# A change to a kernel

A Trainium2 kernel in raw Bass. Each change is traced through the code before it is run; then its result is given, and at the end why.

## The inputs

From the reference program:

~~~python
kernel_name = 'mk_prb_d1_jaxref_r4_c3cc49'
_drawn_inputs = setup_inputs
def setup_inputs(seed: int=0):
    np.random.seed(seed)
    _w = jnp.asarray
    def _L0_attn_setup():
        import jax, jax.numpy as jnp
        import numpy as np
        N_HEAD = 16
        N_EMBED = 512
        N_BLOCK = 512
        THETA = 10000.0
        def _rope_cos_sin(n_head, head_dim):
            freqs = THETA ** (-(jnp.arange(0, head_dim, 2, dtype=jnp.float32) / head_dim))
            t = jnp.arange(n_head, dtype=jnp.float32)
            ang = jnp.outer(t, freqs)
            return (jnp.cos(ang)[None, :, None, :], jnp.sin(ang)[None, :, None, :])
        def _apply_rope(x, cos, sin):
            B, H, T, hd = x.shape
            xp = x.reshape(B, H, T, hd // 2, 2)
            a, b = (xp[..., 0], xp[..., 1])
            out = jnp.stack([a * cos - b * sin, a * sin + b * cos], axis=-1)
            return out.reshape(B, H, T, hd)
        key = jax.random.key(seed)
        ks = jax.random.split(key, 5)
        E = N_EMBED
        x = jax.random.normal(ks[0], (2, 512, E), dtype=jnp.float32)
        s = 1.0 / np.sqrt(E)
        w_attn = jax.random.normal(ks[1], (E, 3 * E), dtype=jnp.float32) * s
        b_attn = jnp.zeros((3 * E,), dtype=jnp.float32)
        w_proj = jax.random.normal(ks[2], (E, E), dtype=jnp.float32) * s
        b_proj = jnp.zeros((E,), dtype=jnp.float32)
        return {'x': x, 'w_attn': w_attn, 'b_attn': b_attn, 'w_proj': w_proj, 'b_proj': b_proj}
    _L0_attn_in = _L0_attn_setup()
    def _L0_ffn_setup():
        import jax, jax.numpy as jnp
        import numpy as np
        TOP_K = 2
        key = jax.random.key(seed)
        k1, k2, k3, k4 = jax.random.split(key, 4)
        B, S, H, I, E = (2, 256, 512, 352, 8)
        hidden_states = jax.random.normal(k1, (B, S, H), dtype=jnp.float32)
        gate_w = jax.random.normal(k2, (E, H), dtype=jnp.float32) * (1.0 / np.sqrt(H))
        w1 = jax.random.normal(k3, (E, 2 * I, H), dtype=jnp.float32) * (1.0 / np.sqrt(H))
        w2 = jax.random.normal(k4, (E, H, I), dtype=jnp.float32) * (1.0 / np.sqrt(I))
        return {'hidden_states': hidden_states, 'gate_w': gate_w, 'w1': w1, 'w2': w2}
    _L0_ffn_in = _L0_ffn_setup()
    _d = {'L0_attn_x': _L0_attn_in['x'], 'L0_attn_w_attn': _L0_attn_in['w_attn'], 'L0_attn_b_attn': _L0_attn_in['b_attn'], 'L0_attn_w_proj': _L0_attn_in['w_proj'], 'L0_attn_b_proj': _L0_attn_in['b_proj'], 'L0_ffn_gate_w': _L0_ffn_in['gate_w'], 'L0_ffn_w1': _L0_ffn_in['w1'], 'L0_ffn_w2': _L0_ffn_in['w2']}
    _x0 = _d['L0_attn_x']
    _d['L0_attn_x'] = jax.random.normal(jax.random.fold_in(jax.random.key(seed), 1), (2, 1024, 512), dtype=_x0.dtype)
    del _x0
    return _d
def setup_inputs(seed=0):
    import zlib
    import numpy as np
    out = dict(_drawn_inputs(seed))
    spreads = {'L0_attn_b_attn': (0.0, 0.8), 'L0_attn_b_proj': (0.0, 0.1)}
    factors = {}
    for name, (base, spread) in spreads.items():
        noise = np.random.default_rng([zlib.crc32(name.encode()), seed]).standard_normal(out[name].shape)
        drawn = base * np.exp(spread * noise) if base else spread * noise
        out[name] = jnp.asarray(drawn.astype(out[name].dtype))
    for name, factor in factors.items():
        out[name] = (out[name] * factor).astype(out[name].dtype)
    return out
~~~

## The kernel

This version passes the check below. Parts that the changes do not touch are left out, as marked.

~~~python
import concourse.bass as bass
from concourse import mybir
from contextlib import ExitStack
F32 = mybir.dt.float32
F32R = mybir.dt.float32r
BF16 = mybir.dt.bfloat16
U32 = mybir.dt.uint32
I32 = mybir.dt.int32
ALU = mybir.AluOpType
ACT = mybir.ActivationFunctionType
AX = mybir.AxisListType
P = 128
B, S, D = 2, 1024, 512
T = B * S
H, HD = 16, 32
DK = D // P
CH = 512
NCH = T // CH
TPC = CH // P
NT = T // P
E, I, TOPK = 8, 352, 2
HG = P // HD
NG = H // HG
QK_TILES = 2 * NG
# ... lines 25 to 29 left out
def as_f32(ap):
    return ap.bitcast(F32)
class Memory:
    def __init__(self, nc, ctx):
        self.nc, self.ctx = nc, ctx
    def sbuf(self, name, shape, dtype):
        return self.ctx.enter_context(self.nc.sbuf_tensor(name, shape, dtype))
    def psum(self, name, shape, dtype=F32):
        return self.ctx.enter_context(self.nc.psum_tensor(name, shape, dtype))
    def sem(self, name):
        return self.ctx.enter_context(self.nc.semaphore(name))
def project_qkv(nc, keep, scratch, x, w_attn, bias_qk, bias_qk_pair, bias_v, gate_t, rope_cos, rope_sin,
                rope_cos_col, rope_sin_col):
    ctx = ExitStack()
    with ctx:
# ... lines 45 to 50 left out
        turned = m.sbuf("turned", [P, DK, D], F32)
# ... lines 52 to 73 left out
        xn = m.sbuf("xn", [P, TPC, D], F32)
        ident, logits = m.sbuf("ident", [P, P], F32), keep["logits"]
        RING = 6
        banks = [m.psum(f"bank{i}", [P, CH]) for i in range(RING)]
        USES = DK + 1 + TPC + QK_TILES + 1
# ... lines 79 to 93 left out
        pool_chain = m.sem("pool_chain")
# ... lines 95 to 116 left out
        def _(sp):
# ... lines 118 to 124 left out
            with sp.Fori(0, NCH) as c:
                sp.wait_ge(xn_done, (c + 1) * TPC)
                sp.dma_start(xn_view[bass.ds(c, 1)].rearrange("c p a d -> (c p) a d"), xn[:]).then_inc(xn_stored, 16)
                for a in range(TPC):
                    sp.wait_ge(v_ready, c * TPC + (a + 1))
                    sp.dma_start(v_view[:, bass.ds(c * TPC + a, 1), :], st_v[:, a:a + 1, :]).then_inc(v_free[a], 16)
                for i in range(QK_TILES):
                    sp.wait_ge(st_ready, c * QK_TILES + (i + 1))
                    sp.dma_start(qk_hi_view[i, :, bass.ds(c * CH, CH)], as_f32(st_hi[:, i % STG, :])).then_inc(st_free[i % STG], 16)
                    sp.dma_start(qk_lo_view[i, :, bass.ds(c * CH, CH)], as_f32(st_lo[:, i % STG, :])).then_inc(st_free[i % STG], 16)
# ... lines 135 to 141 left out
        def _(pool):
            nc.gpsimd.memset(ident[:], 0.0).then_inc(pool_chain, 1)
            pool.wait_ge(pool_chain, 1)
# ... lines 145 to 150 left out
            for i, (lo, hi) in enumerate(parts[1:]):
                w = w_raw[:, :, lo:hi]
                pair = w.rearrange("p k (n two) -> p k n two", two=2)
# ... lines 154 to 159 left out
                last.then_inc(pool_chain, 1)
                done += 1
                pool.wait_ge(pool_chain, done)
                for k in range(DK):
                    last = nc.gpsimd.tensor_tensor(w[:, k, :], w[:, k, :], cos_row[:], ALU.mult)
                last.then_inc(pool_chain, 1)
                done += 1
                pool.wait_ge(pool_chain, done)
                nc.gpsimd.tensor_tensor(w, w, turned[:], ALU.add).then_inc(pool_chain, 1)
                done += 1
                pool.wait_ge(pool_chain, done)
                nc.gpsimd.tensor_copy(w_hi[:, :, lo:hi], w).then_inc(pool_chain, 1)
                done += 1
                pool.wait_ge(pool_chain, done)
                nc.gpsimd.tensor_tensor(w_lo[:, :, lo:hi], w, as_f32(w_hi[:, :, lo:hi]), ALU.subtract).then_inc(wqk_done, 1)
            for c in range(1, NCH):
                pool.wait_ge(rstd_done, 2)
                pool.wait_ge(bank_full, (c - 1) * USES + DK)
                pool.wait_ge(xn_stored, c * 16)
                for a in range(TPC):
                    t = c * TPC + a
                    nc.gpsimd.tensor_scalar(xn[:, a, :], x_raw[:, t, :], mean_var[:, t, 0:1], rstd[:, t:t + 1],
                                            ALU.subtract, ALU.mult).then_inc(xn_done, 1)
        @block.scalar
        def _(act):
# ... lines 185 to 192 left out
            for i in (1, 0, 2):
                lo, hi = parts[i]
                act.dma_start(w_raw[:, :, lo:hi], w_view[:, :, lo:hi]).then_inc(w_in[i], 16)
# ... lines 196 to 199 left out
            nc.scalar.copy(gate_hi[:], gate_raw[:]).then_inc(whi_done, 1)
# ... lines 201 to 210 left out
            nc.scalar.copy(w_hi[:, :, 2 * D:3 * D], w_raw[:, :, 2 * D:3 * D]).then_inc(whi_done, 1)
            act.wait_ge(bias_done, 1)
            with act.Fori(0, NCH) as c:
                for k in range(DK):
                    act.wait_ge(bank_full, c * USES + (k + 1))
                    nc.scalar.copy(xt_hi[:, k, :], banks[k % RING][:]).then_inc(hi_done, 1)
                for i in range(QK_TILES):
                    u = U_QK + i
                    act.wait_ge(bank_full, c * USES + (u + 1))
# ... lines 220 to 223 left out
        def _(dve):
            n = [0]
            def link(ins):
                n[0] += 1
                ins.then_inc(chain, 1)
                dve.wait_ge(chain, n[0])
            def invert(lo, hi, number):
                r, v, t = rstd[:, lo:hi], mean_var[:, lo:hi, 1], newton[:, lo:hi]
                dve.wait_ge(root_done, number)
# ... lines 233 to 237 left out
                dve.wait_ge(rstd_done, number)
# ... lines 239 to 255 left out
            nc.vector.tensor_tensor(gate_lo[:], gate_raw[:], as_f32(gate_hi[:]), ALU.subtract).then_inc(wlo_done, 1)
            dve.wait_ge(whi_done, 2)
            nc.vector.tensor_tensor(w_lo[:, :, 2 * D:3 * D], w_raw[:, :, 2 * D:3 * D], as_f32(w_hi[:, :, 2 * D:3 * D]),
                                    ALU.subtract).then_inc(wlo_done, 1)
# ... lines 260 to 264 left out
            with dve.Fori(0, NCH) as c:
                HI = DK + QK_TILES
                for k in range(DK):
                    dve.wait_ge(hi_done, c * HI + (k + 1))
                    nc.vector.tensor_tensor(xt_lo[:, k, :], banks[k % RING][:], as_f32(xt_hi[:, k, :]),
                                            ALU.subtract).then_inc(bank_free, 1)
                u = U_GATE
                dve.wait_ge(bank_full, c * USES + (u + 1))
                nc.vector.tensor_copy(logits_t[0:E, :], banks[u % RING][0:E, :]).then_inc(bank_free, 1)
                for a in range(TPC):
                    u = U_V + a
                    dve.wait_ge(bank_full, c * USES + (u + 1))
                    dve.wait_ge(v_free[a], (c + 1) * 16)
                    nc.vector.tensor_tensor(st_v[:, a, :], banks[u % RING][:], bias_v_row[:], ALU.add).then_inc(v_ready, 1)
                for i in range(QK_TILES):
                    u = U_QK + i
                    dve.wait_ge(hi_done, c * HI + (DK + i + 1))
                    nc.vector.scalar_tensor_tensor(st_lo[:, i % STG, :], banks[u % RING][:], bias_rot[:, i:i + 1],
                                                   as_f32(st_hi[:, i % STG, :]), ALU.add, ALU.subtract).then_inc(st_ready, 1)
                u = U_LT
                dve.wait_ge(bank_full, c * USES + (u + 1))
                nc.vector.tensor_copy(logits[:, bass.ds(c * TPC, TPC), :],
                                      banks[u % RING][:].rearrange("p (a q) -> p a q", q=P)[:, :, 0:E]).then_inc(bank_free, 1)
        @block.tensor
        def _(pe):
# ... lines 290 to 292 left out
            def claim(c, u):
                if u >= RING:
                    sem, per, number = reads[u - RING]
                    pe.wait_ge(sem, c * per + number + (sem is bank_free))
                else:
                    pe.wait_ge(bank_free, c * (DK + 2) + 1)
# ... lines 299 to 306 left out
            with pe.Fori(0, NCH) as c:
# ... lines 308 to 324 left out
                for i in range(QK_TILES):
                    u = U_QK + i
                    if i % NG == 0:
                        pe.wait_ge(wqk_done, i // NG + 1)
# ... lines 329 to 338 left out
def route(nc, keep, scratch):
    ctx = ExitStack()
    with ctx:
# ... lines 342 to 346 left out
        before = m.sbuf("before", [P, P], BF16)
# ... lines 348 to 364 left out
        place = m.sbuf("place", [P, NT, E], F32)
# ... lines 366 to 371 left out
        consts, pool_chain = m.sem("consts_r"), m.sem("pool_chain_r")
        chain, shift_done, exp_done = m.sem("chain_r"), m.sem("shift_done_r"), m.sem("exp_done_r")
# ... lines 374 to 376 left out
        def _(pool):
            nc.gpsimd.iota(iota_e[:], pattern=[[1, E]], base=0, channel_multiplier=0,
                           allow_small_or_imprecise_dtypes=True).then_inc(consts, 1)
            nc.gpsimd.iota(iota_rows[:], pattern=[[P, NT]], base=0, channel_multiplier=0,
                           allow_small_or_imprecise_dtypes=True).then_inc(consts, 1)
            nc.gpsimd.iota(iota_tile[:], pattern=[[1, SLOT_TILES]], base=0, channel_multiplier=0,
                           allow_small_or_imprecise_dtypes=True).then_inc(consts, 1)
            pool.wait_ge(consts, 3)
            nc.gpsimd.memset(ones[:], 1.0).then_inc(consts, 1)
            nc.gpsimd.memset(before[:], 0.0).then_inc(pool_chain, 1)
            pool.wait_ge(pool_chain, 1)
            nc.gpsimd.affine_select(out=before[:], in_=before[:], compare_op=ALU.is_ge, fill=1.0, base=0,
                                    pattern=[[-1, P]], channel_multiplier=1).then_inc(consts, 1)
        @block.scalar
        def _(act):
            act.wait_ge(shift_done, 1)
            nc.scalar.activation(expd[:], shifted[:], ACT.Exp).then_inc(exp_done, 1)
        @block.tensor
        def _(pe):
            pe.wait_ge(consts, 5)
            pe.wait_ge(both_done, 1)
            rows = both[:].rearrange("p a e -> p (a e)")
            nc.tensor.matmul(rank_ps[:, 0:NT * E], before[:], rows, start=True, stop=True).then_inc(counted, 1)
            nc.tensor.matmul(total_ps[:, 0:NT * E], ones[:], rows, start=True, stop=True).then_inc(counted, 1)
        @block.vector
        def _(dve):
            n = [0]
            def link(ins):
                n[0] += 1
                ins.then_inc(chain, 1)
# ... lines 407 to 411 left out
            V.tensor_tensor(shifted[:], logits[:], per_tile(top1[:]), ALU.subtract).then_inc(shift_done, 1)
            dve.wait_ge(exp_done, 1)
# ... lines 414 to 423 left out
            dve.wait_ge(consts, 5)
# ... lines 425 to 452 left out
            V.tensor_copy(keep["slot"][:], slot_f[:])
# ... lines 454 to 458 left out
def experts(nc, keep, scratch, x, w_proj, b_proj, w1_t, w2_t):
    ctx = ExitStack()
    with ctx:
# ... lines 462 to 467 left out
        ident = m.sbuf("ident3", [P, P], F32)
        RES = 4
        res = m.sbuf("res", [P, RES, D], F32)
        rows = m.sbuf("rows", [P, 2, D], F32)
# ... lines 472 to 478 left out
        down = [m.psum(f"down{r}", [P, CH]) for r in range(2)]
        ident_done, pool_chain = m.sem("ident3_done"), m.sem("pool_chain3")
# ... lines 481 to 484 left out
        biased, proj_full, res_done = m.sem("biased"), m.sem("proj_full"), m.sem("res_done")
        rows_in = [m.sem(f"rows_in{r}") for r in range(2)]
        y_out = [m.sem(f"y_out{r}") for r in range(2)]
        turned, turned_read = m.sem("rows_turned"), m.sem("rows_t_done")
# ... lines 489 to 491 left out
        x_rows = x.rearrange("b (a p) d -> (b a) p d", p=P)
        res_rows = scratch["res"].rearrange("(a p) d -> a p d", p=P)
        in_rows = scratch["routed"].rearrange("(a p) d -> a p d", p=P)
        y_rows = scratch["y"].rearrange("(a p) d -> a p d", p=P)
        block = ctx.enter_context(nc.Block())
        def run_tiles(engine, tile):
            for i in range(4):
                tile(i, i % 2, i // 2)
            with engine.Fori(2, (SLOT_TILES - 1) // 2) as pairs:
# ... lines 501 to 503 left out
        def past(i, least):
            return not isinstance(i, int) or i >= least
        def early(i):
            return isinstance(i, int) and i < 2
        @block.sync
        def _(sp):
            sp.dma_start(wp[:], w_proj.rearrange("(g p) d -> p g d", p=P)).then_inc(wp_in, 16)
            for a in range(NT + 2):
                if a < NT:
# ... lines 513 to 515 left out
                    sp.dma_start(res[:, r, :], x_rows[a]).then_inc(res_in[r], 16)
                if a >= 2:
                    sp.wait_ge(res_done, a - 1)
                    sp.dma_start(res_rows[a - 2], res[:, (a - 2) % RES, :]).then_inc(res_out[(a - 2) % RES], 16)
            def tile(i, r, half):
                if not early(i):
                    sp.wait_ge(turned, i - 1)
                sp.dma_start(rows[:, r:r + 1, :], in_rows[bass.ds(i, 1)].rearrange("a p d -> p a d")).then_inc(rows_in[r], 16)
# ... lines 524 to 527 left out
        def _(pool):
            nc.gpsimd.memset(ident[:], 0.0).then_inc(pool_chain, 1)
            pool.wait_ge(pool_chain, 1)
            nc.gpsimd.affine_select(out=ident[:], in_=ident[:], compare_op=ALU.not_equal, fill=1.0, base=0,
                                    pattern=[[-1, P]], channel_multiplier=1).then_inc(ident_done, 1)
            pool.wait_ge(bp_in, 16)
            for a in range(NT):
                pool.wait_ge(res_in[a % RES], 16 * (a // RES + 1))
                nc.gpsimd.tensor_tensor(res[:, a % RES, :], res[:, a % RES, :], bp[:], ALU.add).then_inc(biased, 1)
            for e in range(E):
                pool.wait_ge(weights_in[e], 3 * 16)
                pool.sem_inc(expert_ready, 1)
            def tile(i, r, half):
                pool.wait_ge(y_read, i + 1)
                pool.dma_start(y_rows[bass.ds(i, 1)].rearrange("a p d -> p a d"), y[:, r:r + 1, :]).then_inc(y_out[r], 16)
            run_tiles(pool, tile)
            pool.wait_ge(y_out[0], 16 * ((SLOT_TILES + 1) // 2))
            pool.wait_ge(y_out[1], 16 * (SLOT_TILES // 2))
        @block.scalar
        def _(act):
# ... lines 548 to 554 stand in the diff
            def rows_to_sbuf(i, r):
                act.wait_ge(turned, i + 1)
                if not early(i):
                    act.wait_ge(gu_full, 2 * (i - 1))
                nc.scalar.copy(rows_t[r][:], turn_ps[:]).then_inc(turned_read, 1)
            def y_to_sbuf(i, r, half):
                act.wait_ge(y_full, i + 1)
                if not early(i):
                    act.wait_ge(y_out[r], half * 16)
                nc.scalar.copy(y[:, r, :], down[r][:]).then_inc(y_read, 1)
            def tile(i, r, half):
                if past(i, 2):
                    y_to_sbuf(i - 2, r, half - 1)
                act.wait_ge(gu_full, i * 2 + 1)
                if past(i, 1):
                    act.wait_ge(hidden_done, i)
                nc.scalar.activation(gated[:], gu[r][0][:, 0:I], ACT.Silu).then_inc(silu_done, 1)
                if not (isinstance(i, int) and i == SLOT_TILES - 1):
# ... lines 573 to 578 left out
        def _(dve):
            for a in range(NT):
                dve.wait_ge(proj_full, a + 1)
                dve.wait_ge(biased, a + 1)
                nc.vector.tensor_tensor(res[:, a % RES, :], gu[a % 2][0][:], res[:, a % RES, :], ALU.add).then_inc(res_done, 1)
# ... lines 584 to 589 left out
            def tile(i, r, half):
                if not (isinstance(i, int) and i == 0):
# ... lines 592 to 600 left out
        def _(pe):
            pe.wait_ge(wp_in, 16)
            for a in range(NT):
                if a >= 2:
                    pe.wait_ge(res_done, a - 1)
                for g in range(NG):
                    last = nc.tensor.matmul(gu[a % 2][0][:], o_t[:, g, a * P:(a + 1) * P], wp[:, g, :],
                                            start=(g == 0), stop=(g == NG - 1))
                last.then_inc(proj_full, 1)
            pe.wait_ge(ident_done, 1)
            pe.wait_ge(res_done, NT)
            def turn_rows(i, r, half):
                pe.wait_ge(rows_in[r], (half + 1) * 16)
                if not (isinstance(i, int) and i == 0):
                    pe.wait_ge(turned_read, i)
                for k in range(DK):
                    last = nc.tensor.transpose(turn_ps[:, k * P:(k + 1) * P], rows[:, r, k * P:(k + 1) * P], ident[:])
                last.then_inc(turned, 1)
            def up(i, r, e, j):
                for k in range(DK):
                    last = nc.tensor.matmul(gu[r][j][:, 0:I], rows_t[r][:, k * P:(k + 1) * P],
                                            w1[:, bass.ds(e, 1), k, j * I:(j + 1) * I].rearrange("p o n -> p (o n)"),
# ... lines 623 to 642 left out
            def tile(i, r, half):
                if past(i, 2):
                    before = expert_of(i - 2)
                e = expert_of(i)
                if past(i, 2):
                    down_product(i - 2, r, before)
# ... lines 649 to 655 left out
                if not (isinstance(i, int) and i == SLOT_TILES - 1):
# ... lines 657 to 663 left out
def combine(nc, keep, scratch, out):
    RINGS = 4
    ctx = ExitStack()
    with ctx:
        m = Memory(nc, ctx)
        first = m.sbuf("first", [P, RINGS, D], F32)
        second = m.sbuf("second", [P, RINGS, D], F32)
        total = m.sbuf("total_out", [P, RINGS, D], F32)
        weight, slot = keep["weight"], keep["slot"]
        got = [[m.sem(f"got{j}{r}") for r in range(RINGS)] for j in range(TOPK)]
# ... lines 674 to 676 left out
        res_rows = scratch["res"].rearrange("(a p) d -> a p d", p=P)
# ... lines 678 to 680 left out
        def _(pool):
            for a in range(NT):
# ... lines 683 to 685 left out
                for j, row in enumerate((first, second)):
                    pool.indirect_dma_start(out=row[:, r, :], out_offset=None, in_=scratch["y"],
                                            in_offset=bass.IndirectOffsetOnAxis(ap=slot[:, j, a:a + 1], axis=0)).then_inc(got[j][r], 16)
# ... lines 689 to 695 left out
                    sp.dma_start(total[:, r, :], res_rows[a]).then_inc(res_in[r], 16)
                if a >= 2:
                    sp.wait_ge(both_added, a - 1)
                    sp.dma_start(out_rows[a - 2], total[:, (a - 2) % RINGS, :]).then_inc(stored[(a - 2) % RINGS], 16)
            for s in stored:
                sp.wait_ge(s, 16 * NT // RINGS)
        @block.vector
        def _(dve):
            for a in range(NT):
                r, nth = a % RINGS, 16 * (a // RINGS + 1)
                dve.wait_ge(res_in[r], nth)
                dve.wait_ge(got[0][r], nth)
                nc.vector.scalar_tensor_tensor(total[:, r, :], first[:, r, :], weight[:, 0, a:a + 1], total[:, r, :],
                                               ALU.mult, ALU.add).then_inc(one_added, 1)
                dve.wait_ge(got[1][r], nth)
# ... lines 711 to 810 stand in the diff
            nc.gpsimd.affine_select(out=mask_m[:], in_=mask_m[:], compare_op=ALU.is_ge, fill=NEG, base=0,
                                    pattern=[[-1, P]], channel_multiplier=1).then_inc(consts, 1)
# ... lines 813 to 980 stand in the diff
        "qk_hi": nc.dram_tensor("qk_hi", [2 * D, T], F32).ap(),
        "qk_lo": nc.dram_tensor("qk_lo", [2 * D, T], F32).ap(),
        "v": nc.dram_tensor("v_all", [T, D], F32).ap(),
        "routed": nc.dram_tensor("routed", [SLOT_TILES * P, D], F32).ap(),
        "y": nc.dram_tensor("y_all", [SLOT_TILES * P, D], F32).ap(),
        "res": nc.dram_tensor("res_all", [T, D], F32).ap(),
        "xn": nc.dram_tensor("xn_all", [T, D], F32).ap(),
    }
    ctx = ExitStack()
    with ctx:
        m = Memory(nc, ctx)
        keep = {"logits": m.sbuf("logits", [P, NT, E], F32)}
        project_qkv(nc, keep, scratch, x, w_attn, bias_qk, bias_qk_pair, bias_v, gate_t, rope_cos, rope_sin,
                    rope_cos_col, rope_sin_col)
        keep["slot"] = m.sbuf("slot", [P, TOPK, NT], U32)
        keep["weight"] = m.sbuf("weight", [P, TOPK, NT], F32)
        keep["tile_expert"] = m.sbuf("tile_expert", [1, SLOT_TILES], I32)
        keep["o_t"] = m.sbuf("o_t", [P, NG, T], F32)
        route(nc, keep, scratch)
        attend(nc, keep, scratch)
        experts(nc, keep, scratch, x, w_proj, b_proj, w1_t, w2_t)
        combine(nc, keep, scratch, out)
def kernel(L0_attn_x, L0_attn_w_attn, L0_attn_b_attn, L0_attn_w_proj, L0_attn_b_proj, L0_ffn_gate_w, L0_ffn_w1, L0_ffn_w2):
# ... lines 1004 to 1006 left out
    half = HD // 2
    freqs = np.float32(10000.0) ** (-(np.arange(0, HD, 2, dtype=np.float32) / np.float32(HD)))
# ... lines 1009 to 1015 left out
    pair = b_qk.reshape(-1, 2)[:, ::-1].reshape(-1)
    laid_out = {
        "x": L0_attn_x, "w_attn": L0_attn_w_attn, "bias_qk": columns(b_qk), "bias_qk_pair": columns(pair),
# ... lines 1019 to 1029 left out
    args.append(nc.dram_tensor("out_0", (B, S, D), F32, kind="ExternalOutput").ap())
# ... lines 1031 to 1033 left out
~~~

## The check

Each version is built for the chip and then run in the instruction-level simulator with its race detector on. The run must end, and the outputs must be finite and agree with the reference within bounds. A version can fail by a data race, a semaphore race, a deadlock, NaN or inf, wrong values, a read of memory that it has not written, or a refusal by the build. The simulator fills memory that was never written with NaN and refuses most reads of bytes that still belong to an earlier tile. The race detector takes semaphore waits and drains, with what follows from them, as order. Queue order serves between TensorE's matmuls and transposes, except in the row-tile case below; on another engine it does not order a compute instruction's write after an earlier compute instruction's read, whatever the distance. It also counts as data races, when nothing orders them, two engines on one PSUM bank and 32-partition quadrant, reads included; two matmuls from different row tiles of one tiling mode into one bank and quadrant; and two Pool instructions in which different Q7 cores both read or both write the same 16 partitions, the cores being counted from each operand's start partition. A wait on an engine's compute instruction covers its earlier compute instructions. Most reads of SBUF or PSUM bytes last written under another tensor's name are refused, padding included.

## Change 1, to the kernel above

~~~diff
--- before.py
+++ after.py
@@ -548,7 +548,7 @@
             act.dma_start(bp[:], b_proj.partition_broadcast(P)).then_inc(bp_in, 16)
             for e in range(E):
                 if e:
-                    act.wait_ge(res_done, 2 * e)
+                    act.wait_ge(res_done, min(3 * e, NT))
                 act.dma_start(w1[:, e], w1_t[e].rearrange("(k p) n -> p k n", p=P)).then_inc(weights_in[e], 16)
                 act.dma_start(w2[:, e, 0:2, :], w2_t[e, 0:2 * P, :].rearrange("(k p) n -> p k n", p=P)).then_inc(weights_in[e], 16)
                 act.dma_start(w2[0:I - 2 * P, e, 2, :], w2_t[e, 2 * P:I, :]).then_inc(weights_in[e], 16)
@@ -711,100 +711,129 @@
                 dve.wait_ge(one_added, a + 1)
                 nc.vector.scalar_tensor_tensor(total[:, r, :], second[:, r, :], weight[:, 1, a:a + 1], total[:, r, :],
                                                ALU.mult, ALU.add).then_inc(both_added, 1)
-def attend(nc, keep, scratch, extra=None):
-    ROUNDS = B * NG
+def attend(nc, keep, scratch):
+    PAIR = 2
+    PAIRS = HG // PAIR
+    SETS = B * PAIRS
+    ROUNDS = NG * SETS
     TQ = S // P
+    NC = S // CH
     STACK = 3 * HD + 2
-    steps = [(c, pair, j) for c in range(S // CH) for pair in range(HG // 2) for j in range((c + 1) * TPC)]
+    steps = [(c, j) for c in range(NC) for j in range((c + 1) * TPC)]
     NS = len(steps)
-    units = [(h, i, c) for h in range(HG) for i in range(TQ) for c in range(i // TPC + 1)]
+    units = [(h, i, c) for h in range(PAIR) for i in range(TQ) for c in range(i // TPC + 1)]
     NU = len(units)
-    FIRST, PER = 5, 3
-    USES = NU + 2
-    TURN = FIRST + (NU + PER - 1) // PER
+    PER = NU // NS
+    RING = 3
+    TURN_STEP = 2
+    TURN_AT = TURN_STEP * PER
+    TURN_BANK = TURN_AT % RING
+    def place(u):
+        return u + (u >= TURN_AT)
+    def bank_at(at):
+        return 1 if at == NU else at % RING
+    def bank_before(at, turned):
+        back, bank = 0, bank_at(at)
+        while True:
+            at -= 1
+            if at < 0:
+                back, at = back + 1, NU
+            if bank_at(at) == bank and (turned or at != TURN_AT):
+                return back, at
     ctx = ExitStack()
     with ctx:
         m = Memory(nc, ctx)
-        q_st = [m.sbuf(f"q_stack{b}", [P, HG, S], F32R) for b in range(B)]
-        k_st = [m.sbuf(f"k_stack{b}", [P, HG, S], F32R) for b in range(B)]
-        v_st = [m.sbuf(f"v_ones{b}", [P, TQ, HG, 2 * HD], F32) for b in range(B)]
+        q_st = [m.sbuf(f"q_stack{i}", [P, PAIR, S], F32R) for i in range(SETS)]
+        k_st = [m.sbuf(f"k_stack{i}", [P, PAIR, S], F32R) for i in range(SETS)]
+        v_st = [m.sbuf(f"v_ones{i}", [P, TQ, PAIR, 2 * HD], F32) for i in range(SETS)]
         PR = 3
-        probs = m.sbuf("probs", [P, PR, 2, CH], F32)
-        o_raw = m.sbuf("o_raw", [P, 2, CH], F32)
-        sums = m.sbuf("sums", [P, 2, CH], F32)
-        inv = m.sbuf("inv", [P, 2, CH], F32)
-        mx = m.sbuf("mx", [P, HG, TQ], F32)
-        mx_far = m.sbuf("mx_far", [P, HG, TQ - TPC], F32)
-        row_hi = m.sbuf("row_hi", [HG * TQ, P], F32R)
-        row_lo = m.sbuf("row_lo", [HG * TQ, P], F32R)
+        probs = m.sbuf("probs", [P, PR, PAIR, CH], F32)
+        o_raw = m.sbuf("o_raw", [P, NC, CH], F32)
+        sums = m.sbuf("sums", [P, NC, CH], F32)
+        inv = m.sbuf("inv", [P, NC, CH], F32)
+        mx = [m.sbuf(f"mx{i}", [P, PAIR, TQ], F32) for i in range(2)]
+        mx_far = m.sbuf("mx_far", [P, PAIR, TQ - TPC], F32)
+        row_hi = m.sbuf("row_hi", [PAIR * TQ, P], F32R)
+        row_lo = m.sbuf("row_lo", [PAIR * TQ, P], F32R)
         ident = m.sbuf("ident2", [P, P], F32)
         ident16 = m.sbuf("ident16", [P, P], BF16)
         mask_m = m.sbuf("mask_m", [P, P], BF16)
         mask_t = m.sbuf("mask_t", [P, P], BF16)
+        XR = 4
+        x_rows = m.sbuf("x_rows", [P, XR, D], F32)
         o_t = keep["o_t"]
-        st = [[m.psum(f"scores_t{r}{h}", [P, CH]) for h in range(2)] for r in range(2)]
-        ot = [m.psum(f"o_acc{r}", [P, CH]) for r in range(2)]
-        mb = [m.psum(f"maxima{r}", [P, CH]) for r in range(2)]
-        x_rows = m.sbuf("x_rows", [P, 2, D], F32)
-        x_rows_in = [m.sem(f"x_rows_in{r}") for r in range(2)]
-        scattered = [m.sem(f"scattered{r}") for r in range(2)]
-        xn_rows = scratch["xn"].rearrange("(a p) d -> a p d", p=P)
-        consts = m.sem("consts")
-        minus_ones = m.sem("minus_ones")
-        pool_chain = m.sem("pool_chain2")
-        loaded = [m.sem(f"stack_in{b}") for b in range(B)]
+        scores_t = [m.psum(f"scores_t{r}", [P, CH]) for r in range(RING)]
+        o_acc = [m.psum(f"o_acc{c}", [P, CH]) for c in range(NC)]
+        mb = [m.psum(f"maxima{r}", [P, CH]) for r in range(RING)]
+        x_rows_in = [m.sem(f"x_rows_in{r}") for r in range(XR)]
+        scattered = [m.sem(f"scattered{r}") for r in range(XR)]
+        blank, consts, minus_ones = m.sem("blank"), m.sem("consts"), m.sem("minus_ones")
+        loaded = [m.sem(f"stack_in{i}") for i in range(SETS)]
         row_in = m.sem("row_in")
         m_full = m.sem("m_full")
         m_free = m.sem("m_free")
-        mx_done = m.sem("mx_done")
-        far_done = m.sem("far_done")
-        row_hi_done = m.sem("row_hi_done")
+        mx_done, turned = m.sem("mx_done"), m.sem("mx_turned")
+        row_hi_done, row_lo_done = m.sem("row_hi_done"), m.sem("row_lo_done")
         st_full = m.sem("st_full")
         exp_done = m.sem("exp_done")
         pv_done = m.sem("pv_done")
-        ot_free = m.sem("ot_free")
+        o_read = m.sem("o_read")
         norm_done = m.sem("norm_done")
         inv_done = m.sem("inv_done")
-        LOADS = 6 + TQ
+        QUARTERS = TPC
+        LOADS = 6 + PAIR
+        NORMS = NC * QUARTERS
         def stack_rows(name):
             return scratch[name].rearrange("(r h d) t -> r d h t", r=2, d=HD)
-        v_rows = scratch["v"].rearrange("(a p) (h d) -> p a h d", p=P, d=HD)
+        v_rows = scratch["v"].rearrange("(a p) (h d) -> h p a d", p=P, d=HD)
+        xn_rows = scratch["xn"].rearrange("(a p) d -> a p d", p=P)
         block = ctx.enter_context(nc.Block())
+        def run_rounds(engine, round_):
+            round_(0, 0, 0)
+            with engine.Fori(0, NG - 1) as g:
+                for s in range(1, SETS + 1):
+                    round_(g * SETS + s, s % SETS, g + s // SETS)
+            for s in range(1, SETS):
+                round_((NG - 1) * SETS + s, s, NG - 1)
+        def below(n, number):
+            return n < number if isinstance(n, int) else number > 1
         @block.sync
         def _(sp):
-            for s, n in ((m_free, 2), (exp_done, 4), (pv_done, 3), (ot_free, 2), (norm_done, 8)):
+            for s, n in ((exp_done, RING), (pv_done, PR), (o_read, NC), (norm_done, NORMS)):
                 sp.sem_inc(s, n)
-            def load(g, b):
-                heads, toks = bass.ds(g * HG, HG), slice(b * S, (b + 1) * S)
-                for part, r, (hi0, hi1, lo) in ((q_st[b], 0, (0, 2, 1)), (k_st[b], 1, (0, 1, 2))):
+            def load(i, g):
+                b, pair = i // PAIRS, i % PAIRS
+                toks = slice(b * S, (b + 1) * S)
+                for part, r, (hi0, hi1, lo) in ((q_st[i], 0, (0, 2, 1)), (k_st[i], 1, (0, 1, 2))):
                     for at, name in ((hi0, "qk_hi"), (lo, "qk_lo"), (hi1, "qk_hi")):
-                        sp.dma_start(as_f32(part[at * HD:(at + 1) * HD, :, :]), stack_rows(name)[r, :, heads, toks]).then_inc(loaded[b], 16)
-                for a in range(TQ):
-                    sp.dma_start(v_st[b][:, a, :, 0:HD], v_rows[:, b * TQ + a, heads, :]).then_inc(loaded[b], 16)
-            def rows(n, b):
-                sp.wait_ge(m_free, n * USES + (USES + 2))
+                        sp.dma_start(as_f32(part[at * HD:(at + 1) * HD, :, :]),
+                                     stack_rows(name)[r, :, bass.ds(g * HG + pair * PAIR, PAIR), toks]).then_inc(loaded[i], 16)
+                for h in range(PAIR):
+                    src = v_rows[bass.ds(g * HG + pair * PAIR + h, 1), :, b * TQ:(b + 1) * TQ, :]
+                    sp.dma_start(v_st[i][:, :, h, 0:HD], src.rearrange("o p a d -> (o p) a d")).then_inc(loaded[i], 16)
+            def rows(n, i):
+                sp.wait_ge(row_lo_done, n + 1)
                 for at, row in ((3 * HD, row_hi), (3 * HD + 1, row_lo)):
-                    sp.dma_start(as_f32(q_st[b][at:at + 1, :, :].rearrange("o h (i t) -> o (h i) t", t=P)),
+                    sp.dma_start(as_f32(q_st[i][at:at + 1, :, :].rearrange("o h (i t) -> o (h i) t", t=P)),
                                  as_f32(row[:])).then_inc(row_in, 16)
-            load(0, 0)
-            load(0, 1)
+            def round_(n, i, g):
+                if below(n, ROUNDS - 3):
+                    if not (isinstance(n, int) and n == 0):
+                        sp.wait_ge(pv_done, n * NS + PR)
+                    load((i + 3) % SETS, g + (i + 3) // SETS)
+                if below(n, ROUNDS - 1):
+                    rows(n + 1, (i + 1) % SETS)
+            for i in range(3):
+                load(i, 0)
             rows(0, 0)
-            with sp.Fori(0, NG - 1) as g:
-                for b in range(B):
-                    n = g * B + b
-                    rows(n + 1, 1 - b)
-                    sp.wait_ge(pv_done, n * NS + (NS + 3))
-                    load(g + 1, b)
-            rows(ROUNDS - 1, 1)
+            run_rounds(sp, round_)
         @block.gpsimd
         def _(pool):
-            nc.gpsimd.memset(ident[:], 0.0).then_inc(pool_chain, 1)
-            nc.gpsimd.memset(ident16[:], 0.0).then_inc(pool_chain, 1)
-            nc.gpsimd.memset(mask_m[:], 0.0).then_inc(pool_chain, 1)
-            nc.gpsimd.memset(mask_t[:], 0.0).then_inc(pool_chain, 1)
-            for b in range(B):
-                nc.gpsimd.memset(v_st[b][:, :, :, HD:2 * HD], 1.0).then_inc(consts, 1)
-            pool.wait_ge(pool_chain, 4)
+            for t in (ident, ident16, mask_m, mask_t):
+                nc.gpsimd.memset(t[:], 0.0).then_inc(blank, 1)
+            for i in range(SETS):
+                nc.gpsimd.memset(v_st[i][:, :, :, HD:2 * HD], 1.0).then_inc(consts, 1)
+            pool.wait_ge(blank, 4)
             for t in (ident, ident16):
                 nc.gpsimd.affine_select(out=t[:], in_=t[:], compare_op=ALU.not_equal, fill=1.0, base=0,
                                         pattern=[[-1, P]], channel_multiplier=1).then_inc(consts, 1)
@@ -813,168 +842,186 @@
             nc.gpsimd.affine_select(out=mask_t[:], in_=mask_t[:], compare_op=ALU.is_ge, fill=NEG, base=0,
                                     pattern=[[1, P]], channel_multiplier=-1).then_inc(consts, 1)
             for a in range(NT):
-                r = a % 2
-                if a >= 2:
-                    pool.wait_ge(scattered[r], 16 * TOPK * (a // 2))
+                r = a % XR
+                if a >= XR:
+                    pool.wait_ge(scattered[r], 16 * TOPK * (a // XR))
                 pool.dma_start(x_rows[:, r, :], xn_rows[a]).then_inc(x_rows_in[r], 16)
-                pool.wait_ge(x_rows_in[r], 16 * (a // 2 + 1))
+                pool.wait_ge(x_rows_in[r], 16 * (a // XR + 1))
                 for j in range(TOPK):
                     pool.indirect_dma_start(out=scratch["routed"], out_offset=bass.IndirectOffsetOnAxis(
                         ap=keep["slot"][:, j, a:a + 1], axis=0), in_=x_rows[:, r, :], in_offset=None).then_inc(scattered[r], 16)
             for s in scattered:
-                pool.wait_ge(s, 16 * TOPK * NT // 2)
+                pool.wait_ge(s, 16 * TOPK * NT // XR)
         @block.scalar
         def _(act):
             def row_high(n):
-                act.wait_ge(m_full, n * (NU + 1) + (NU + 1))
+                act.wait_ge(turned, n + 1)
                 if not (isinstance(n, int) and n == 0):
                     act.wait_ge(row_in, n * 32)
-                nc.scalar.copy(row_hi[:], mb[NU % 2][0:HG * TQ, 0:P]).then_inc(row_hi_done, 1)
-            def round_(n, b, more):
-                for k, (c, pair, j) in enumerate(steps):
+                nc.scalar.copy(row_hi[:], mb[TURN_BANK][0:PAIR * TQ, 0:P]).then_inc(row_hi_done, 1)
+            def o_out(n, i, c, h, row):
+                at = (i % PAIRS * PAIR + h) * HD
+                to = (o_raw, sums)[row][at:at + HD, c, :]
+                if h == 0 and row == 0:
+                    act.wait_ge(pv_done, n * NS + ((c + 1) * (c + 2) // 2 * TPC + PR))
+                    if i % PAIRS == 0:
+                        act.wait_ge(norm_done, n * (NORMS // PAIRS) + (c + 1) * QUARTERS)
+                ins = nc.scalar.copy(to, o_acc[c][(2 * h + row) * HD:(2 * h + row + 1) * HD, :])
+                if h == 1 and row == 1:
+                    ins.then_inc(o_read, 1)
+            def round_(n, i, g):
+                for k, (c, j) in enumerate(steps):
                     w = min(CH, (c + 1) * CH - j * P)
-                    r, slot = k % 2, k % PR
-                    for h in range(2):
-                        act.wait_ge(st_full, n * (2 * NS) + (2 * k + h + 1))
-                        act.wait_ge(pv_done, n * NS + (k + 1))
-                        nc.scalar.activation(probs[:, slot, h, 0:w], st[r][h][:, 0:w], ACT.Exp).then_inc(exp_done, 1)
-                    for e, (ce, pe_, je) in enumerate(steps):
-                        if je == (ce + 1) * TPC - 1 and (k == e + 1 or (k == e == NS - 1)):
-                            o_out(n, ce, pe_, e)
-                    if more and k == TURN:
+                    for h in range(PAIR):
+                        e = PAIR * k + h
+                        act.wait_ge(st_full, n * (PAIR * NS) + (e + 1))
+                        if h == 0:
+                            act.wait_ge(pv_done, n * NS + (k + 1))
+                        nc.scalar.activation(probs[:, k % PR, h, 0:w], scores_t[e % RING][:, 0:w], ACT.Exp).then_inc(exp_done, 1)
+                        if k in (1, 2) and not (isinstance(n, int) and n == 0):
+                            o_out(n - 1, (i - 1) % SETS, 1, k - 1, h)
+                        if k in (TPC + 1, TPC + 2):
+                            o_out(n, i, 0, k - TPC - 1, h)
+                    if k == TURN_STEP and below(n, ROUNDS - 1):
                         row_high(n + 1)
-            def o_out(n, c, pair, e):
-                seg = 2 * c + pair
-                act.wait_ge(pv_done, n * NS + (e + 4))
-                act.wait_ge(norm_done, n * 8 + (4 * c + 4))
-                for h in range(2):
-                    at = (2 * pair + h) * HD
-                    nc.scalar.copy(o_raw[at:at + HD, c, :], ot[seg % 2][2 * HD * h:2 * HD * h + HD, :])
-                    last = nc.scalar.copy(sums[at:at + HD, c, :], ot[seg % 2][2 * HD * h + HD:2 * HD * (h + 1), :])
-                last.then_inc(ot_free, 1)
             row_high(0)
-            with act.Fori(0, NG - 1) as g:
-                for b in range(B):
-                    round_(g * B + b, b, True)
-            round_(ROUNDS - 2, 0, True)
-            round_(ROUNDS - 1, 1, False)
+            run_rounds(act, round_)
+            for h in range(PAIR):
+                for row in range(2):
+                    o_out(ROUNDS - 1, SETS - 1, 1, h, row)
         @block.vector
         def _(dve):
-            def unit(n, u):
-                h, i, c = units[u]
-                w = min(CH, (i + 1) * P - c * CH)
-                dve.wait_ge(m_full, n * (NU + 1) + (u + 1))
-                to = mx[:, h, i:i + 1] if c == 0 else mx_far[:, h, i - TPC:i - TPC + 1]
-                nc.vector.tensor_reduce(to, mb[u % 2][:, 0:w], AX.X, ALU.max).then_inc(m_free, 1)
-            def join(n):
-                dve.wait_ge(m_free, n * USES + (NU + 2))
-                nc.vector.tensor_tensor(mx[:, :, TPC:TQ], mx[:, :, TPC:TQ], mx_far[:], ALU.max).then_inc(mx_done, 1)
+            def unit(n, i, u):
+                h, t, c = units[u]
+                w = min(CH, (t + 1) * P - c * CH)
+                dve.wait_ge(m_full, n * NU + (u + 1))
+                to = mx[i % 2][:, h, t:t + 1] if c == 0 else mx_far[:, h, t - TPC:t - TPC + 1]
+                nc.vector.tensor_reduce(to, mb[bank_at(place(u))][:, 0:w], AX.X, ALU.max).then_inc(m_free, 1)
+            def join(n, i):
+                dve.wait_ge(m_free, n * NU + NU)
+                far = mx[i % 2][:, :, TPC:TQ]
+                nc.vector.tensor_tensor(far, far, mx_far[:], ALU.max).then_inc(mx_done, 1)
             def row_low(n):
                 dve.wait_ge(row_hi_done, n + 1)
-                if not (isinstance(n, int) and n == 0):
-                    dve.wait_ge(row_in, n * 32)
-                nc.vector.tensor_tensor(row_lo[:], mb[NU % 2][0:HG * TQ, 0:P], as_f32(row_hi[:]), ALU.subtract).then_inc(m_free, 2)
-            def norm(n, g, b, c, q):
-                cols = slice(q * P, (q + 1) * P)
-                dve.wait_ge(ot_free, n * 4 + (2 * c + 2 + 2))
-                dve.wait_ge(norm_done, n * 8 + (4 * c + q + 1))
+                nc.vector.tensor_tensor(row_lo[:], mb[TURN_BANK][0:PAIR * TQ, 0:P], as_f32(row_hi[:]), ALU.subtract).then_inc(row_lo_done, 1)
+            def norm(n, i, g, c, q):
+                b, cols = i // PAIRS, slice(q * P, (q + 1) * P)
+                number = (n - 1) * (NORMS // PAIRS) + (c * QUARTERS + q + 1)
+                dve.wait_ge(o_read, n * NC + (c + 1 + NC))
+                dve.wait_ge(norm_done, number)
                 nc.vector.reciprocal(inv[:, c, cols], sums[:, c, cols]).then_inc(inv_done, 1)
-                dve.wait_ge(inv_done, n * 8 + (4 * c + q + 1))
+                dve.wait_ge(inv_done, number)
                 nc.vector.scalar_tensor_tensor(o_t[:, bass.ds(g, 1), b * S + c * CH + q * P:b * S + c * CH + (q + 1) * P],
                                                o_raw[:, c:c + 1, cols], SCALE, inv[:, c:c + 1, cols], ALU.mult, ALU.mult).then_inc(norm_done, 1)
-            def round_(n, g, b, more):
+            def round_(n, i, g):
                 for k in range(NS):
-                    if more:
-                        for u in range((k - FIRST) * PER, (k - FIRST + 1) * PER):
-                            if 0 <= u < NU:
-                                unit(n + 1, u)
-                        if k == TURN - 1:
-                            join(n + 1)
-                    if 9 <= k < 13:
-                        norm(n, g, b, 0, k - 9)
-                if more:
-                    row_low(n + 1)
-                for q in range(4):
-                    norm(n, g, b, 1, q)
-            for b in range(B):
-                nc.vector.memset(as_f32(k_st[b][3 * HD:STACK, :, :]), -1.0).then_inc(minus_ones, 1)
+                    if k == TURN_STEP + 1 and below(n, ROUNDS - 1):
+                        row_low(n + 1)
+                    if below(n, ROUNDS - 2):
+                        for u in range(k * PER, (k + 1) * PER):
+                            unit(n + 2, (i + 2) % SETS, u)
+                    if i % PAIRS == PAIRS - 1 and TPC + 4 <= k:
+                        norm(n, i, g, 0, k - TPC - 4)
+                    if i % PAIRS == 0 and TPC + 1 <= k <= TPC + 4 and not (isinstance(n, int) and n == 0):
+                        norm(n - 1, (i - 1) % SETS, g - (i == 0), 1, k - TPC - 1)
+                if below(n, ROUNDS - 2):
+                    join(n + 2, (i + 2) % SETS)
+            for i in range(SETS):
+                nc.vector.memset(as_f32(k_st[i][3 * HD:STACK, :, :]), -1.0).then_inc(minus_ones, 1)
             for u in range(NU):
-                unit(0, u)
-            join(0)
-            row_low(0)
-            with dve.Fori(0, NG - 1) as g:
-                for b in range(B):
-                    round_(g * B + b, g, b, True)
-            round_(ROUNDS - 2, NG - 1, 0, True)
-            round_(ROUNDS - 1, NG - 1, 1, False)
+                unit(0, 0, u)
+            join(0, 0)
+            for u in range(NU):
+                if u == TURN_AT + 2:
+                    row_low(0)
+                unit(1, 1, u)
+            join(1, 1)
+            run_rounds(dve, round_)
+            for q in range(QUARTERS):
+                norm(ROUNDS - 1, SETS - 1, NG - 1, 1, q)
         @block.tensor
         def _(pe):
-            def unit(n, b, u):
-                h, i, c = units[u]
-                w = min(CH, (i + 1) * P - c * CH)
-                diag = i // TPC == c
-                pe.wait_ge(m_free, n * USES + max(u + 1, 2))
-                out = mb[u % 2]
-                last = nc.tensor.matmul(out[:, 0:w], q_st[b][0:3 * HD, h, i * P:(i + 1) * P],
-                                        k_st[b][0:3 * HD, h, c * CH:c * CH + w], start=True, stop=not diag)
+            def claim(n, at):
+                first = isinstance(n, int) and n <= 1
+                back, before = bank_before(at, not (first and n == 0))
+                if first and n == 1 and back and before == TURN_AT:
+                    assert False
+                if first and n - back < 0:
+                    return
+                if before == TURN_AT:
+                    pe.wait_ge(row_lo_done, n - back)
+                else:
+                    pe.wait_ge(m_free, (n - back) * NU + (before - (before > TURN_AT) + 1))
+            def unit(n, i, u):
+                h, t, c = units[u]
+                w = min(CH, (t + 1) * P - c * CH)
+                diag = t // TPC == c
+                claim(n, place(u))
+                out = mb[bank_at(place(u))]
+                last = nc.tensor.matmul(out[:, 0:w], q_st[i][0:3 * HD, h, t * P:(t + 1) * P],
+                                        k_st[i][0:3 * HD, h, c * CH:c * CH + w], start=True, stop=not diag)
                 if diag:
                     last = nc.tensor.matmul(out[:, w - P:w], ident16[:], mask_m[:], start=False, stop=True)
                 last.then_inc(m_full, 1)
-            def turn(n):
+            def turn(n, i, frame):
                 pe.wait_ge(mx_done, n + 1)
-                pe.wait_ge(m_free, n * USES + (NU + 1))
-                nc.tensor.transpose(mb[NU % 2][0:HG * TQ, 0:P], mx[:].rearrange("p h i -> p (h i)"), ident[:]).then_inc(m_full, 1)
-            def scores(n, b, k):
-                c, pair, j = steps[k]
+                claim(frame, TURN_AT)
+                nc.tensor.transpose(mb[TURN_BANK][0:PAIR * TQ, 0:P], mx[i % 2][:].rearrange("p h i -> p (h i)"), ident[:]).then_inc(turned, 1)
+            def scores(n, i, k, h):
+                c, j = steps[k]
                 t0 = max(c * CH, j * P)
                 w = (c + 1) * CH - t0
                 diag = j >= c * TPC
-                pe.wait_ge(exp_done, n * (2 * NS) + (2 * k + 2))
-                for h in range(2):
-                    out = st[k % 2][h]
-                    head = 2 * pair + h
-                    last = nc.tensor.matmul(out[:, 0:w], k_st[b][0:STACK, head, j * P:(j + 1) * P],
-                                            q_st[b][0:STACK, head, t0:t0 + w], start=True, stop=not diag)
-                    if diag:
-                        last = nc.tensor.matmul(out[:, 0:P], ident16[:], mask_t[:], start=False, stop=True)
-                    last.then_inc(st_full, 1)
-            def values(n, b, k):
-                c, pair, j = steps[k]
+                e = PAIR * k + h
+                pe.wait_ge(exp_done, n * (PAIR * NS) + (e + 1))
+                out = scores_t[e % RING]
+                last = nc.tensor.matmul(out[:, 0:w], k_st[i][0:STACK, h, j * P:(j + 1) * P],
+                                        q_st[i][0:STACK, h, t0:t0 + w], start=True, stop=not diag)
+                if diag:
+                    last = nc.tensor.matmul(out[:, 0:P], ident16[:], mask_t[:], start=False, stop=True)
+                last.then_inc(st_full, 1)
+            def values(n, i, k):
+                c, j = steps[k]
                 w = min(CH, (c + 1) * CH - j * P)
-                seg = 2 * c + pair
                 if j == 0:
-                    pe.wait_ge(ot_free, n * 4 + (seg + 1))
-                pe.wait_ge(exp_done, n * (2 * NS) + (2 * k + 2 + 4))
-                for h in range(2):
-                    last = nc.tensor.matmul(ot[seg % 2][2 * HD * h:2 * HD * (h + 1), CH - w:CH], v_st[b][:, j, 2 * pair + h, :],
+                    pe.wait_ge(o_read, n * NC + (c + 1))
+                pe.wait_ge(exp_done, n * (PAIR * NS) + (PAIR * (k + 1) + RING))
+                for h in range(PAIR):
+                    last = nc.tensor.matmul(o_acc[c][2 * HD * h:2 * HD * (h + 1), CH - w:CH], v_st[i][:, j, h, :],
                                             probs[:, k % PR, h, 0:w], start=(j == 0), stop=(j == (c + 1) * TPC - 1))
                 last.then_inc(pv_done, 1)
-            def round_(n, g, b, more):
-                pe.wait_ge(row_in, n * 32 + 32)
-                scores(n, b, 0)
+            def round_(n, i, g):
+                if below(n, ROUNDS - 2):
+                    pe.wait_ge(loaded[(i + 2) % SETS], (g + ((i + 2) // SETS + 1)) * 16 * LOADS)
                 for k in range(NS):
-                    if k + 1 < NS:
-                        scores(n, b, k + 1)
-                    if more:
-                        if k == FIRST:
-                            pe.wait_ge(loaded[1 - b], (g + b + 1) * 16 * LOADS)
-                        for u in range((k - FIRST) * PER, (k - FIRST + 1) * PER):
-                            if 0 <= u < NU:
-                                unit(n + 1, 1 - b, u)
-                        if k == TURN:
-                            turn(n + 1)
-                    values(n, b, k)
-            pe.wait_ge(consts, 6)
-            pe.wait_ge(minus_ones, 2)
+                    if k == TURN_STEP and below(n, ROUNDS - 1):
+                        turn(n + 1, (i + 1) % SETS, n + 2)
+                    for h in range(PAIR):
+                        if k + 1 < NS:
+                            scores(n, i, k + 1, h)
+                        elif below(n, ROUNDS - 1):
+                            if h == 0:
+                                pe.wait_ge(row_in, n * 32 + 64)
+                            scores(n + 1, (i + 1) % SETS, 0, h)
+                        if below(n, ROUNDS - 2):
+                            unit(n + 2, (i + 2) % SETS, k * PER + h)
+                    values(n, i, k)
+            pe.wait_ge(consts, SETS + 4)
+            pe.wait_ge(minus_ones, SETS)
             pe.wait_ge(loaded[0], 16 * LOADS)
             for u in range(NU):
                 unit(0, 0, u)
-            turn(0)
-            with pe.Fori(0, NG - 1) as g:
-                for b in range(B):
-                    round_(g * B + b, g, b, True)
-            round_(ROUNDS - 2, NG - 1, 0, True)
-            round_(ROUNDS - 1, NG - 1, 1, False)
+            pe.wait_ge(loaded[1], 16 * LOADS)
+            for u in range(NU):
+                if u == TURN_AT:
+                    turn(0, 0, 1)
+                unit(1, 1, u)
+            pe.wait_ge(row_in, 32)
+            for h in range(PAIR):
+                scores(0, 0, 0, h)
+            nc.disable_value_cache = True
+            run_rounds(pe, round_)
+            nc.disable_value_cache = False
 def attention_and_experts(nc, x, w_attn, bias_qk, bias_qk_pair, bias_v, w_proj, b_proj, gate_t, w1_t, w2_t,
                           rope_cos, rope_sin, rope_cos_col, rope_sin_col, out):
     scratch = {
~~~

### Trace

1. The diff, hunk by hunk.
 - `experts`, scalar queue: the weight-load gate on `res_done` goes from `2 * e` to `min(3 * e, NT)`.
 - `attend`, constants: a round becomes one pair of heads. New `PAIR`, `SETS`, `RING`, `TURN_AT`, `place`, `bank_at`, `bank_before`.
 - Buffers: four-set `q_st`, `k_st`, `v_st`; `mx` doubled; `x_rows` has four slots. PSUM is `scores_t` 3, `o_acc` 2, `mb` 3.
 - Semaphores: `far_done` is dropped, `ot_free` becomes `o_read`, and `turned` and `row_lo_done` are new. `m_free` gets no start value.
 - Sync queue: `run_rounds`, with loads three rounds ahead and `rows` one ahead.
 - Pool queue: `blank` replaces `pool_chain`, and the scatter ring is four.
 - Scalar, vector and tensor queues: maxima run two rounds ahead and the turn one ahead, with new waits throughout.

2. Constants. HG = 4, NG = 4, B = 2, so PAIRS = 2, SETS = 4, ROUNDS = 16. TPC = 4 and NC = 2 give steps 4 + 8, so NS = 12. Per head the units are 4·1 + 4·2 = 12, so NU = 24 and PER = 2. TURN_AT = 4, TURN_BANK = 4 % 3 = 1. `place` maps u 0..3 to 0..3 and 4..23 to 5..24; place 24 is sent to bank 1. PSUM is 3 + 2 + 3 = 8 banks, exactly the eight of 2 KiB that the Trainium skill's PSUM page gives. SBUF: the q, k, v and probs totals are unchanged, and `x_rows` grows 4 KiB to 8 KiB. The phase holds about 150 KiB per partition, far below the limit.

3. First hunk. Does a gate of 3e stall? At e = 1 it waits 3, at e = 5 it waits 15, at e = 6 and 7 it waits 16 = NT, all reached by the sixteen `res_done` increments on the vector queue. The projection's printed lines do not need expert weights. Closed.

4. Scores, probabilities and values. `exp_done` starts at 3. `scores` waits for n·24 + e + 1, which means exp e − 3 is done, matching the ring of three. `values` waits for 24n + 2(k + 1) + 3, both exps of step k. ACT's `pv_done` wait of 12n + k + 1 over a start of 3 means values k − 3, matching PR = 3. Consistent.

5. Output accumulators. Can `values` overwrite `o_acc[1]` unread? It waits `o_read` ≥ 2n + 2. The start is 2, and round n − 1 adds one for c = 0 and one for c = 1, giving 2 + 2(n − 1) + 2 = 2n + 2. For c = 0, 2n + 1 requires round n − 1's first read. ACT issues the c = 1 copies at k = 1 and 2 of the next round, before PE needs them at k = 4. Closed.

6. Normalisation. In round 1, c = 0, q = 0 the number is 1, against a start of 8. In round 3 it is 9, after round 1's eight norms, or earlier ones with the start counted. ACT's wait at even n, 4n + 4(c + 1), is 12 for n = 2, c = 0, which is 8 plus the four c = 0 norms. Closed.

7. Loads and rows. A load in round n into set i − 1 waits `pv_done` ≥ 12n + 3, all values of round n − 1, the last user of that set. PE's wait in round 0 is for `loaded[2]` ≥ 16·8 and `LOADS` = 6 + 2 = 8. `row_lo` no longer waits for `row_in` directly; `row_high` waits it and `row_low` waits `row_hi_done`, so the order carries over. `mx_far` is rewritten first at u = 5, after PE's turn, which waits `mx_done` of the preceding join. All close.

8. The ring of maxima, first frames. `unit(0, 0, 3)` at place 3, bank 0, has place 0 before it and waits `m_free` ≥ 1. In frame 0 the turn slot is skipped, so place 7 (bank 1) looks back to place 1. In frame 1, place 1 looks back to place 24 of frame 0: 0·24 + 24 = 24, after all of frame 0. `turn(0, 0, 1)` calls `claim(1, 4)`: place 1 of frame 1, wait 24 + 2 = 26, supplied by `unit(1, 1, 1)`. Place 7 of frame 1 waits `row_lo_done` ≥ 1. Sound.

9. A middle trip, round 5. The turn of round 6 uses frame 7: `claim(7, 4)` waits 7·24 + 2 = 170. Units of frame 7 run in this very round; u = 0 and 1 are issued on PE at k = 0, before the turn at k = 2, and DVE reads both at k = 0. DVE's `row_low` at k = 3 follows. The wait is met.

10. The last trips. `run_rounds` ends with n = 13, 14, 15 as integers. Which conditions hold at n = 14? `if k == TURN_STEP and below(n, ROUNDS - 1)` gives 14 < 15, so `turn(n + 1, (i + 1) % SETS, n + 2)` is `turn(15, 3, 16)`. `if below(n, ROUNDS - 2)` gives 14 < 14, false, so no unit of frame 16 is issued on PE, and DVE's same condition issues no reduction.

11. Does `claim(16, 4)` know that frame 16 is empty? `first` is false for 16. `bank_before(4, True)` goes to place 3 (bank 0), 2 (bank 2), 1 (bank 1) and returns `(0, 1)`. The else arm is `pe.wait_ge(m_free, (n - back) * NU + (before - (before > TURN_AT) + 1))` = 16·24 + 2 = 386.

12. What can `m_free` reach? Its only increment is `.then_inc(m_free, 1)` in DVE's `unit`. The prologue gives frames 0 and 1, 48; rounds 0 to 13 give frames 2 to 15, 14·24 = 336. The total is 384. The sync queue's start list names `exp_done`, `pv_done`, `o_read` and `norm_done`, not `m_free`, and `row_low` now raises `row_lo_done` instead. So 386 is never reached.

13. Who stops with it? PE sits in round 14 at k = 2 ahead of the transpose. ACT waits `turned` ≥ 16 in `row_high(15)`, DVE waits `row_hi_done` ≥ 16, and sync waits `row_lo_done` ≥ 16. Nothing else can release PE.

14. Weighing. Ring orders, accumulators, loads and norms close through round 13. The turn of the last round claims its bank through a frame whose units never run, two counts above the semaphore's final value, on every schedule. A hang in round 14 of `attend` is the forecast.

Verdict before the run: it deadlocks (chance of passing: 3 in 100).

### Result

The version deadlocked.

~~~text
DeadlockException: Deadlock detected!
simulate(): machine quiescent with 40 timeline(s) still parked — deadlock:
  core 0 I-1198: parked on SemWait { wait: SyncWait { sync_type: semaphore, id: 167, ant_name: Some("row_lo_done"), wait_mode: sem_ge_imm, wait_value: Some(16), wait_reg: None }, receive_overhead_ns: 0 }
  core 0 I-2188: parked on SemWait { wait: SyncWait { sync_type: semaphore, id: 165, ant_name: Some("mx_turned"), wait_mode: sem_ge_imm, wait_value: Some(16), wait_reg: None }, receive_overhead_ns: 4 }
  core 0 I-3203: parked on SemWait { wait: SyncWait { sync_type: semaphore, id: 166, ant_name: Some("row_hi_done"), wait_mode: sem_ge_imm, wait_value: Some(16), wait_reg: None }, receive_overhead_ns: 7 }
  core 0 I-6531: parked on SemWait { wait: SyncWait { sync_type: semaphore, id: 163, ant_name: Some("m_free"), wait_mode: sem_ge_imm, wait_value: Some(386), wait_reg: None }, receive_overhead_ns: 29 }
[cut]
~~~

## Trying a fix

Steps 10 to 12 found this: `turn(15, 3, 16)` makes I-6531 wait for `m_free` at 386, above its total of 384. The waits for 16 are step 13's followers. The repair must skip only the empty frame's claim; `mx_done` at 16 already orders the bank's last reads.

~~~diff
--- before.py
+++ after.py
@@ -966,5 +966,6 @@
             def turn(n, i, frame):
                 pe.wait_ge(mx_done, n + 1)
-                claim(frame, TURN_AT)
+                if below(frame, ROUNDS):
+                    claim(frame, TURN_AT)
                 nc.tensor.transpose(mb[TURN_BANK][0:PAIR * TQ, 0:P], mx[i % 2][:].rearrange("p h i -> p (h i)"), ident[:]).then_inc(turned, 1)
             def scores(n, i, k, h):
~~~

Frame 15's last unit uses bank 1, and `join(15, 3)` waits for all 384 reads before `mx_done` reaches 16. Its place 7 also waited for `row_lo_done` at 15, so the previous turn is read. Loop frames stop at 14 and frame 15 keeps its claim. No count or buffer changes. Recounting rows, loads, accumulators and norms finds no second fault; the risk is a race after round 14 that the hang hid. Chance of passing: 88 in 100.

The patched version passed the check.

The run confirms that the patched version ends and passes; it was not run on a chip. The guard cures the fault: it drops an unreachable wait and leaves the rounds ahead, rings and overlap as they were. "The repair must skip only the empty frame's claim" is too strong: a claim on unit 23 of frame 15, count 384, would also serve.

## Why change 1 failed

The deciding rule is arithmetic in the code: a wait above the final value of a semaphore that is only raised never ends. Before the change, the turn claimed its bank with `n * USES + (NU + 1)`, counted in the frame of its own units, whose reductions always ran. A chip would hang too; the Trainium skill's page on debugging hangs lists unsatisfiable semaphore waits as a cause (not run).

The trace in hindsight. Steps 10 to 12 decided it, and their arithmetic recounts exactly; the followers in step 13 hold as well.

Step 6 is false where it reads "after round 1's eight norms": `norm_done` starts at 8, so 9 is met after round 1's first norm alone. The hedge that follows does not name that count. It does not touch the cause.

Step 3 leans partly on left-out lines of the sync and vector queues. The patched version has the same `min(3 * e, NT)` gate and completes, which settles that doubt in the simulator.

To carry over. When a pipelined ring computes a wait from a frame number that runs ahead of the work, evaluate that wait for the final trips and compare it with the semaphore's total increments, because a frame whose units are switched off still yields a count.
